# A change to a kernel

A Trainium2 kernel in raw Bass. Each change is traced through the code before it is run; then its result is given, and at the end why.

## The inputs

From the reference program:

~~~python
kernel_name = 'mk_gnn_ffn_d2_gnn_r8_5c246f'
~~~

The reference program's inputs, by name, type and shape:

~~~text
x: float32 [6250, 256]
src: int32 [206250]
dst: int32 [206250]
edge_weight: float32 [206250]
L0_gnn_W: float32 [256, 256]
L0_ffn_router_w1: float32 [256, 128]
L0_ffn_router_b1: float32 [128]
L0_ffn_router_w2: float32 [128, 6]
L0_ffn_router_b2: float32 [6]
L0_ffn_expert_w1: float32 [6, 256, 256]
L0_ffn_expert_b1: float32 [6, 256]
L0_ffn_expert_w2: float32 [6, 256, 256]
L0_ffn_expert_b2: float32 [6, 256]
L0_ffn_expert_w3: float32 [6, 256, 256]
L0_ffn_expert_b3: float32 [6, 256]
L1_gnn_W: float32 [2, 128, 256]
L1_gnn_b: float32 [2, 128]
L1_gnn_a: float32 [2, 256]
L1_ffn_gate_w: float32 [256, 16]
L1_ffn_gate_b: float32 [16]
L1_ffn_w1: float32 [16, 256, 512]
L1_ffn_b1: float32 [16, 512]
L1_ffn_w2: float32 [16, 512, 256]
L1_ffn_b2: float32 [16, 256]
L1_ffn_gamma: float32 [256]
L1_ffn_beta: float32 [256]
~~~

## The kernel

This version passes the check below. Parts that the changes do not touch are left out, as marked.

~~~python
from contextlib import ExitStack, contextmanager
import concourse.bass as bass
from concourse import mybir
ALU = mybir.AluOpType
ACT = mybir.ActivationFunctionType
AX = mybir.AxisListType
F32 = mybir.dt.float32
BF16 = mybir.dt.bfloat16
I32 = mybir.dt.int32
U8 = mybir.dt.uint8
P = 128
EPS = 1e-5
SLOPE = 0.2
N, D, EDGES = 6250, 256, 206250
NT = -(-N // P)
LAST = N - (NT - 1) * P
KD = D // P
# ... lines 18 to 20 left out
BLOCKS = -(-(LANE + NT) // P)
SLOTC = BLOCKS * P
# ... lines 23 to 29 left out
QUAD = 4
LOTS = 4
NROUND = SLOTC // (QUAD * LOTS)
assert NROUND * QUAD * LOTS == SLOTC
# ... lines 34 to 39 stand in the diff
    def enter(self, i, per, start=0):
        self.i, self.per, self.k, self.start = i, per, 0, start
# ... lines 42 to 58 left out
    def sem(name):
        own.append(nc.alloc_semaphore(name=name))
        return own[-1]
# ... lines 62 to 64 left out
def tile_rows(dram, t):
    return dram[bass.ds(t * P, P), :]
def spread(ap, n):
    return ap.unsqueeze(1).to_broadcast([ap.shape[0], n, ap.shape[1]])
def widen(ap, n):
    return ap.unsqueeze(2).to_broadcast([ap.shape[0], ap.shape[1], n])
# ... lines 71 to 73 left out
        self.first, self.last = first, last
# ... lines 75 to 112 left out
    out, at = [], 0
# ... lines 114 to 128 left out
    run = 1 << (level - 7)
# ... lines 130 to 160 left out
def sort_and_project(nc, sem, ps, c, a, dram):
# ... lines 162 to 178 left out
    with ExitStack() as ctx, stage(nc, sem) as (sem, pool_sem):
        sb = lambda n, s, d: ctx.enter_context(nc.sbuf_tensor(n, s, d))
        X, ident, tri, ones, iota, pidx = c["X"], c["ident"], c["tri"], c["ones"], c["iota"], c["pidx"]
# ... lines 182 to 213 left out
        junk = sb("junk", [P, 4, D], F32)
# ... lines 215 to 223 stand in the diff
        x_in = sem("a_x_in")
        w_in = sem("a_w_in")
        cleared = sem("a_cleared")
# ... lines 227 to 230 left out
        summed = sem("a_summed")
# ... lines 232 to 249 left out
        xn_ready = sem("a_xn_ready")
        x_turned = sem("a_x_turned")
        xT_ready = sem("a_xT_ready")
        projected = sem("a_projected")
# ... lines 254 to 260 left out
        psT = ps[:, 6 * 512:6 * 512 + D].rearrange("p (k n) -> p k n", k=KD)
# ... lines 262 to 265 left out
        at, holds = 0, []
# ... lines 267 to 274 left out
        with nc.Block() as block:
            @block.sync
            def _(sp):
# ... lines 278 to 287 left out
                sp.dma_start(X[:, 0:NT - 1, :], a["x"][0:full, :].rearrange(
# ... lines 289 to 297 stand in the diff
                        sp.dma_start(tile_rows(table, i * 2 + s), xp[:, s, :]).then_inc(stored[s], 16)
                sp.wait_ge(xp_ready, NT)
                sp.dma_start(tile_rows(table, NT - 1), xp[:, 0, :]).then_inc(stored[0], 16)
                sp.wait_ge(src_ready, 1)
                sp.dma_start(dram["sorted_src"].rearrange("(g c p) -> c g p", c=P, p=P),
                             src_b[:, :].rearrange("c (g p) -> c g p", p=P)).then_inc(src_out, 16)
# ... lines 304 to 310 stand in the diff
                               allow_small_or_imprecise_dtypes=True).then_inc(consts_set, 1)
                nc.gpsimd.iota(pidx[:, :], pattern=[[0, 1]], base=0, channel_multiplier=1,
                               allow_small_or_imprecise_dtypes=True).then_inc(consts_set, 1)
                nc.gpsimd.iota(lane_i[:, 0:1], pattern=[[0, 1]], base=0, channel_multiplier=1,
                               allow_small_or_imprecise_dtypes=True).then_inc(consts_set, 1)
                nc.gpsimd.iota(tile_no[:, :], pattern=[[1, NT]], base=0, channel_multiplier=0,
# ... lines 317 to 322 stand in the diff
                pool.wait_ge(pool_done, 2)
                nc.gpsimd.affine_select(out=ident[:, :], in_=ident[:, :], compare_op=ALU.not_equal, fill=1.0,
                                        base=0, pattern=[[-1, P]], channel_multiplier=1).then_inc(consts_set, 1)
# ... lines 326 to 328 left out
            def _(dve):
                steps = Count()
                def link(ins):
                    ins.then_inc(dve_done, 1)
                    dve.wait_ge(dve_done, steps.next())
                nc.vector.memset(lane_src[96:P, LANE_LAST:LANE], NT * P).then_inc(pads_set, 1)
# ... lines 335 to 341 stand in the diff
                nc.vector.memset(key[:, LANE:SLOTC], KEY_BASE | NT << TILE_BIT | NOWHERE).then_inc(key_set, 1)
                dve.wait_ge(consts_set, 8)
                link(nc.vector.tensor_scalar(edge_of[:, :], edge_of[:, :], 0.5, None, ALU.add))
# ... lines 345 to 444 left out
            @block.scalar
# ... lines 446 to 452 stand in the diff
                        act.wait_ge(lane_signed, b - DVE_COUNTS - 1)
# ... lines 454 to 586 left out
    _, tiles = nc.values_load_multi_w_load_instructions(
        tid[0:1, bass.ds(quad * QUAD, QUAD)], engines=[engine], min_val=0, max_val=NT,
        skip_runtime_bounds_check_because="the keys hold tiles up to NT")
# ... lines 590 to 592 left out
        sb = lambda n, s, d: ctx.enter_context(nc.sbuf_tensor(n, s, d))
        X, iota, tid = c["X"], c["iota"], c["tid"]
        place = sb("b_place", [P, LOTS, QUAD], I32)
        rows = sb("b_rows", [P, LOTS, QUAD, D], F32)
        spot = sb("b_spot", [P, LOTS, QUAD, P], F32)
        placed = sem("b_placed")
        rows_in = [pool_sem(f"b_rows_in{q}") for q in range(LOTS)]
        spot_ready = sem("b_spot_ready")
        scaled = sem("b_scaled")
        summed = sem("b_summed")
        added = sem("b_added")
        turn = sem("b_turn")
# ... lines 605 to 607 left out
            def _(pool):
                def gather(i, q, first):
                    pool.wait_ge(placed, i * LOTS + (q + 1))
                    if not first:
                        pool.wait_ge(summed, i * (LOTS * QUAD) + (q + 1 - LOTS) * QUAD)
                    pool.sem_inc(turn, 1)
                    for k in range(QUAD):
                        nc.gpsimd.indirect_dma_start(
                            rows[:, q, k, :], None, dram["table0"][:, :],
                            bass.IndirectOffsetOnAxis(place[:, q, k:k + 1], 0)).then_inc(rows_in[q], 16)
                quads(pool, gather)
# ... lines 619 to 633 left out
                def add(i, q, very_first=False):
                    tiles = tiles_of(nc, mybir.EngineType.DVE, tid, i * LOTS + q)
                    for k in range(QUAD):
                        dve.wait_ge(summed, (i * LOTS + q) * QUAD + (k + 1))
                        if not very_first or k > 0:
                            dve.wait_ge(added, (i * LOTS + q) * QUAD + k)
                        dve.sem_inc(turn, 1)
                        at = X[:, bass.ds(tiles[k], 1), :].rearrange("p a d -> p (a d)")
                        nc.vector.tensor_tensor(at, at, bank[q % 2 * QUAD + k][:, 0:D], ALU.add).then_inc(added, 1)
# ... lines 643 to 672 left out
            def _(act):
                def scale(i, q, first):
                    act.wait_ge(rows_in[q], (i + 1) * (16 * QUAD))
                    act.sem_inc(turn, 1)
                    for k in range(QUAD):
                        nc.scalar.activation(rows[:, q, k, :], rows[:, q, k, :], ACT.Copy,
                                             scale=c["w"][:, bass.ds((i * LOTS + q) * QUAD + k, 1)]
                                             ).then_inc(scaled, 1)
                quads(act, scale)
            @block.tensor
            def _(pe):
                def total(i, q, first):
                    pe.wait_ge(spot_ready, i * LOTS + (q + 1))
                    for k in range(QUAD):
                        pe.wait_ge(scaled, (i * LOTS + q) * QUAD + (k + 1))
                        if not first or q >= 2:
                            pe.wait_ge(added, (i * LOTS + q - 2) * QUAD + (k + 1))
                        pe.sem_inc(turn, 1)
                        nc.tensor.matmul(bank[q % 2 * QUAD + k][:, 0:D], spot[:, q, k, :], rows[:, q, k, :],
                                         start=True, stop=True).then_inc(summed, 1)
                quads(pe, total)
# ... lines 694 to 696 left out
MOE = [
    {"E": 6, "widths": [D, 256, 256, D], "ring": 4, "ahead": 2, "blocks": blocks_of(6, 4), "softmax": True,
     "router_w1": "L0_ffn_router_w1", "router_b1": "L0_ffn_router_b1", "router_w2": "L0_ffn_router_w2",
     "router_b2": "L0_ffn_router_b2", "w": ["L0_ffn_expert_w1", "L0_ffn_expert_w2", "L0_ffn_expert_w3"],
     "b": ["L0_ffn_expert_b1", "L0_ffn_expert_b2"], "b_last": "L0_ffn_expert_b3"},
    {"E": 16, "widths": [D, 512, D], "ring": 3, "ahead": 1, "blocks": blocks_of(16, 3), "softmax": False,
# ... lines 703 to 709 stand in the diff
def before(s, ring):
    same = [q for q in range(LOT) if q % ring == s % ring]
    return s - ring if s >= ring else same[-1] - LOT
def after(engine, sem, count):
    if not isinstance(count, int) or count > 0:
        engine.wait_ge(sem, count)
# ... lines 716 to 748 left out
def route(nc, sem, bank, c, a, dram, layer, m):
    E = m["E"]
    L = layer
    hidden = "router_w1" in m
# ... lines 753 to 759 stand in the diff
        xn = sb("xn", [P, LOT, D], F32)
        xT = sb("xT", [P, LOT, KD, P], F32)
        w1 = sb("w1", [P, KD, P], F32)
# ... lines 763 to 767 left out
        tmp = sb("tmp", [P, NT, E], F32)
        hot = [sb(f"hot{k}", [P, NT, E], F32) for k in range(2)]
# ... lines 770 to 774 left out
        run = sb("run", [P, 6, E], F32)
# ... lines 776 to 781 left out
        w_in = sem(f"r{L}_w_in")
# ... lines 783 to 786 left out
        turn = sem(f"r{L}_turn")
        xn_ready = sem(f"r{L}_xn_ready")
        xn_out = [sem(f"r{L}_xn_out{s}") for s in range(LOT)]
        x_turned = sem(f"r{L}_x_turned")
        xT_ready = sem(f"r{L}_xT_ready")
# ... lines 792 to 797 left out
        counted = sem(f"r{L}_counted")
        summed = sem(f"r{L}_summed")
# ... lines 800 to 802 left out
        RT, RH = 3, 2
        psT = [bank[r][:, 0:D].rearrange("p (k n) -> p k n", k=KD) for r in range(RT)]
# ... lines 805 to 807 left out
        NW = 4 if hidden else 2
        H_LAG, LOGIT_LAG = 1, (3 if hidden else 2)
        with nc.Block() as block:
# ... lines 811 to 824 left out
                        sp.dma_start(tile_rows(dram["xn"], i * LOT + s), xn[:, s, :]).then_inc(xn_out[s], 16)
# ... lines 826 to 833 left out
            def _(pool):
                nc.gpsimd.iota(eno[:, :, :], pattern=[[0, NT], [1, E]], base=-1000, channel_multiplier=0,
                               allow_small_or_imprecise_dtypes=True).then_inc(consts_set, 1)
                nc.gpsimd.iota(block_no[:, :], pattern=[[0, 1]], base=0, channel_multiplier=1,
                               allow_small_or_imprecise_dtypes=True).then_inc(consts_set, 1)
            @block.vector
            def _(dve):
                steps = Count()
                def link(ins):
                    ins.then_inc(dve_done, 1)
                    dve.wait_ge(dve_done, steps.next())
# ... lines 845 to 881 left out
# ... lines 882 to 890 stand in the diff
                link(nc.vector.tensor_reduce(run[:, 0, :], member[:, :, :], AX.X, ALU.add))
# ... lines 892 to 942 left out
            def _(pe):
                pe.wait_ge(w_in, 16 * NW)
                def bank_free(sm, i, s, ring):
                    after(pe, sm, i * LOT + (s + 1 - s % LOT + before(s % LOT, ring)))
                def turn_x(i, s):
                    pe.wait_ge(xn_ready, i * LOT + (s + 1))
                    bank_free(xT_ready, i, s, RT)
                    for k in range(KD):
                        last = nc.tensor.transpose(psT[s % RT][:, k, :], xn[:, s, k * P:(k + 1) * P], ident[:, :])
                    last.then_inc(x_turned, 1)
# ... lines 953 to 972 left out
                each_tile(pe, [(turn_x, 0)] + [(sum_h, H_LAG)] * hidden + [(sum_l, LOGIT_LAG)])
                pe.wait_ge(counted, 1)
# ... lines 975 to 980 stand in the diff
    L = layer
    BLOCKS = m["blocks"]
    BR = m["ring"]
    with ExitStack() as ctx, stage(nc, sem) as (sem, pool_sem):
        sb = lambda n, s, d: ctx.enter_context(nc.sbuf_tensor(f"e{L}_{n}", s, d))
        ident, pos, eid = c["ident"], m["pos"], m["eid"]
        W = [m["W0"]] + [sb(f"W{n}", [P, E, widths[n] // P, widths[n + 1]], F32) for n in range(1, NL)]
# ... lines 988 to 999 stand in the diff
        b_ready = sem(f"e{L}_b_ready")
        xr_in = [sem(f"e{L}_xr_in{s}") for s in range(LOT)]
        pos_ready = sem(f"e{L}_pos_ready")
        sent = [pool_sem(f"e{L}_sent{s}") for s in range(LOT)]
        all_sent = sem(f"e{L}_all_sent")
        xb_in = [sem(f"e{L}_xb_in{s}") for s in range(BR)]
        turned = sem(f"e{L}_turned")
# ... lines 1007 to 1013 stand in the diff
        psB = [psZ[n] for n in range(NL - 1)]
        ITER = BLOCKS // BR
        UNITS = [(n, s) for n in range(NL) for s in range(BR)]
        U = len(UNITS)
# ... lines 1018 to 1021 left out
        with nc.Block() as block:
            @block.sync
            def _(sp):
                for n in range(NL - 1):
# ... lines 1026 to 1064 stand in the diff
                def places(i, first):
                    for s in range(LOT):
                        if not first:
                            dve.wait_ge(sent[s], i * 32)
# ... lines 1069 to 1082 stand in the diff
                for j, (n, e) in enumerate(WPARTS):
                    act.wait_ge(sent[LOT - 1], 32 * (j + 1))
# ... lines 1085 to 1156 left out
def combine(nc, sem, bank, c, a, dram, layer, m, out=None):
    E = m["E"]
    L = layer
    final = out is not None
# ... lines 1161 to 1173 stand in the diff
        dev = sb("dev", [P, LOT], F32)
# ... lines 1175 to 1195 stand in the diff
            gamma = sb("gamma", [P, D], F32)
# ... lines 1197 to 1202 left out
        else:
            WIDE = ROW1 + 2
# ... lines 1205 to 1209 left out
            WX = sb("WX", [P, KD, WIDE], F32)
            bias = sb("bias", [1, WIDE], F32)
            bias_rows = sb("bias_rows", [P, WIDE], F32)
            xn = sb("xn", [P, LOT, D], F32)
            xT = sb("xT", [P, LOT, KD, P], F32)
            row = sb("row", [P, LOT, WIDE], F32)
# ... lines 1216 to 1227 left out
            row_ready = sem(f"c{L}_row_ready")
            ss_ready = sem(f"c{L}_ss_ready")
            row_out = [sem(f"c{L}_row_out{s}") for s in range(LOT)]
# ... lines 1231 to 1237 stand in the diff
            return w[:, s % LOT, :] if final else whole(i, s)
# ... lines 1239 to 1245 stand in the diff
                                     ).then_inc(w_in, 16)
                    def load(i, s):
                        after(sp, added, i * LOT + (s + 1 - LOT))
                        sp.dma_start(y[:, s, :], tile_rows(dram["xn"], i * LOT + s)).then_inc(xn_in[s], 16)
                    def store(i, s):
                        sp.wait_ge(tile_done, i * LOT + (s + 1))
                        t = i * LOT + s
                        if isinstance(t, int) and t == NT - 1:
# ... lines 1254 to 1260 stand in the diff
                    sp.dma_start(arow[:, :], a["L1_gnn_a"].rearrange("h (s d) -> (h s) d", s=2)).then_inc(w_in, 16)
                    sp.dma_start(brow[:, :], a["L1_gnn_b"]).then_inc(w_in, 16)
                    sp.wait_ge(b_set, 1)
                    for h in range(2):
                        sp.dma_start(bias[0:1, h * HW:h * HW + HD], a["L1_gnn_b"][h:h + 1, :]).then_inc(w_in, 16)
                    def store_row(i, s):
# ... lines 1267 to 1293 stand in the diff
                    nc.vector.memset(c["ss"][:, NT, :], 0.0)
                    nc.vector.memset(WX[:, :, :], 0.0).then_inc(wx_set, 1)
# ... lines 1296 to 1309 left out
                    for h in range(2):
                        dve.wait_ge(w_turned, h + 1)
                        nc.vector.tensor_copy(WX[:, :, h * HW:h * HW + HD], psX[:, 0:D].rearrange(
                            "p (k n) -> p k n", k=KD)).then_inc(w_ready, 1)
                    dve.wait_ge(ab_summed, 3)
                    nc.vector.tensor_copy(bias_rows[:, :], psR[0]).then_inc(w_ready, 1)
# ... lines 1316 to 1332 stand in the diff
                    nc.vector.bn_stats(stats[:, s % LOT, :], normed(i, s)).then_inc(stats_ready, 1)
                def aggregate(i, s):
# ... lines 1335 to 1363 left out
                def rows(i, s):
# ... lines 1365 to 1369 left out
                    nc.vector.tensor_tensor(row[:, q, :], psR[q % 2], bias_rows[:, :], ALU.add).then_inc(row_ready, 1)
                if final:
# ... lines 1372 to 1397 stand in the diff
                    after(act, inv_ready, i * LOT + (s + 1 - LOT))
# ... lines 1399 to 1404 left out
                def source_scores(i, s):
                    act.wait_ge(row_ready, i * LOT + (s + 1))
                    act.sem_inc(turn, 1)
# ... lines 1408 to 1418 stand in the diff
                    pe.wait_ge(a_ready, 2)
# ... lines 1420 to 1427 left out
                    for h in range(2):
                        pe.wait_ge(w_ready, 2 + h)
                        for k in range(KD):
                            last = nc.tensor.transpose(psX[:, k * P:(k + 1) * P], W[:, h, k * P:(k + 1) * P],
                                                       ident[:, :])
# ... lines 1433 to 1472 stand in the diff
        iota, pidx, tid = c["iota"], c["pidx"], c["tid"]
        PICKS, SPLIT, MAINS = 2, 3, 4
        OCT, RING = 8, 2
        ROUNDS = SLOTC // (OCT * RING)
        assert ROUNDS * OCT * RING == SLOTC
        place = sb("place", [P, RING, OCT], I32)
        rows = sb("rows", [P, RING, OCT, ROW1], F32)
# ... lines 1480 to 1491 left out
        rows_in = [pool_sem(f"g_rows_in{q}") for q in range(RING)]
# ... lines 1493 to 1504 left out
        summed = sem("g_summed")
        added = sem("g_added")
        turn = sem("g_turn")
# ... lines 1508 to 1521 left out
            def _(sp):
                def load(i, q, first):
                    if not first:
                        sp.wait_ge(turned_ready, i * RING + (q + 1 - RING))
                        sp.sem_inc(turn, 1)
                    sp.dma_start(src_rows[:, q, :], dram["sorted_src"][bass.ds((i * RING + q) * (OCT * P), OCT * P)]
                                 .rearrange("(o n) -> o n", o=1).to_broadcast([P, OCT * P])).then_inc(src_in[q], 16)
                octs(sp, load)
# ... lines 1530 to 1592 left out
                def add(i, q, very_first):
                    tiles = tiles_at(mybir.EngineType.DVE, i * RING + q)
                    for k in range(OCT):
                        dve.wait_ge(summed, (i * RING + q) * OCT + (k + 1))
                        if not very_first or k > 0:
                            dve.wait_ge(added, (i * RING + q) * OCT + k)
                        dve.sem_inc(turn, 1)
                        at = acc[:, bass.ds(tiles[k], 1), :].rearrange("p a d -> p (a d)")
                        nc.vector.tensor_tensor(at, at, bank[k % MAINS][:, 0:2 * HW], ALU.add).then_inc(added, 1)
# ... lines 1602 to 1661 left out
                def total(i, q, first):
                    pe.wait_ge(spot_ready, i * RING + (q + 1))
                    for k in range(OCT):
                        pe.wait_ge(scaled, (i * RING + q) * OCT + (k + 1))
                        if not first or q * OCT + k >= MAINS:
                            pe.wait_ge(added, (i * RING + q) * OCT + (k + 1 - MAINS))
                        pe.sem_inc(turn, 1)
                        nc.tensor.matmul(bank[k % MAINS][:, 0:2 * HW], spot[:, q, k, :], rows[:, q, k, 0:2 * HW],
                                         start=True, stop=True).then_inc(summed, 1)
# ... lines 1671 to 1687 left out
def finish_heads(nc, sem, c, acc):
    with ExitStack() as ctx, stage(nc, sem) as (sem, pool_sem):
        sb = lambda n, s, d: ctx.enter_context(nc.sbuf_tensor(f"f_{n}", s, d))
        X = c["X"]
# ... lines 1692 to 1701 left out
        added = sem("f_added")
# ... lines 1703 to 1746 left out
def build(nc, a, out):
    with ExitStack() as ctx:
        def sb(name, shape, dt):
            return ctx.enter_context(nc.sbuf_tensor(name, shape, dt))
        def sem(name):
            return ctx.enter_context(nc.semaphore(name))
        ps = ctx.enter_context(nc.psum_tensor("ps", [P, 8 * 512], F32))
        bank = [ps[:, b * 512:(b + 1) * 512] for b in range(8)]
        dram = {
            "sorted_src": nc.dram_tensor("sorted_src", (SLOTC * P,), U8).ap(),
# ... lines 1757 to 1763 stand in the diff
            "X": sb("X", [P, NT + 1, D], F32),
            "ident": sb("ident", [P, P], F32),
            "tri": sb("tri", [P, P], F32),
            "ones": sb("ones", [P, P], F32),
            "iota": sb("iota", [P, P], F32),
            "pidx": sb("pidx", [P, 1], F32),
        }
        def moe(layer):
# ... lines 1772 to 1780 stand in the diff
                route(nc, sem, bank, c, a, dram, layer, m)
                experts(nc, sem, bank, c, a, dram, layer, m)
                combine(nc, sem, bank, c, a, dram, layer, m, out if layer == 1 else None)
        with ExitStack() as edges:
# ... lines 1785 to 1790 left out
            with nc.sbuf_tensor("acc", [P, NT + 1, 2 * HW], F32) as acc:
# ... lines 1792 to 1813 left out
~~~

## The check

Each version is built for the chip and then run in the instruction-level simulator with its race detector on. The run must end, and the outputs must be finite and agree with the reference within bounds. A version can fail by a data race, a semaphore race, a deadlock, NaN or inf, wrong values, a read of memory that it has not written, or a refusal by the build. The simulator fills memory that was never written with NaN and refuses most reads of bytes that still belong to an earlier tile. The race detector takes semaphore waits and drains, with what follows from them, as order. Queue order serves between TensorE's matmuls and transposes, except in the row-tile case below; on another engine it does not order a compute instruction's write after an earlier compute instruction's read, whatever the distance. It also counts as data races, when nothing orders them, two engines on one PSUM bank and 32-partition quadrant, reads included; two matmuls from different row tiles of one tiling mode into one bank and quadrant; and two Pool instructions in which different Q7 cores both read or both write the same 16 partitions, the cores being counted from each operand's start partition. A wait on an engine's compute instruction covers its earlier compute instructions. Most reads of SBUF or PSUM bytes last written under another tensor's name are refused, padding included.

## Change 1, to the kernel above

~~~diff
--- before.py
+++ after.py
@@ -34,6 +34,8 @@
 HD = D // 2
 HW = HD + 1
 ROW1 = 2 * HW + 2
+SENT = D + 1
+NOROW = 2 * NT * P
 class Count:
     def __init__(self):
         self.n, self.i, self.k = 0, None, 0
@@ -215,9 +217,10 @@
         xn = sb("xn", [P, 2, D], F32)
         xT = sb("xT", [P, KD, P], F32)
         xp = sb("xp", [P, 2, D], F32)
-        zeros = sb("zeros", [P, D], F32)
+        blank = sb("blank", [P, SENT], F32)
         pads_set = sem("a_pads_set")
         zeros_set = sem("a_zeros_set")
+        blank_set = sem("a_blank_set")
         consts_set = sem("a_consts_set")
         pool_done = sem("a_pool_done")
         edges_in = sem("a_edges_in")
@@ -289,9 +292,11 @@
                     "(t p) d -> p t d", p=P)).then_inc(x_in, 16)
                 sp.dma_start(X[0:LAST, NT - 1, :], a["x"][full:N, :]).then_inc(x_in, 16)
                 sp.dma_start(Wn[:, :, :], a["L0_gnn_W"].rearrange("(k p) d -> p k d", p=P)).then_inc(w_in, 16)
-                sp.wait_ge(zeros_set, 1)
-                sp.dma_start(dram["sent"].rearrange("(p r) d -> p r d", p=P),
-                             zeros[:, :].unsqueeze(1).to_broadcast([P, BLOCKS_MAX, D])).then_inc(cleared, 16)
+                sp.wait_ge(blank_set, 2)
+                for layer in range(2):
+                    sp.dma_start(dram["sent"][layer].rearrange("(r p) d -> p r d", p=P),
+                                 blank[:, :].unsqueeze(1).to_broadcast([P, MOE[layer]["blocks"], SENT])
+                                 ).then_inc(cleared, 16)
                 with sp.Fori(0, NT // 2) as i:
                     for s in range(2):
                         sp.wait_ge(xp_ready, i * 2 + s + 1)
@@ -304,7 +309,7 @@
                 sp.wait_ge(src_out, 16)
                 sp.wait_ge(stored[0], 16 * (NT - NT // 2))
                 sp.wait_ge(stored[1], 16 * (NT // 2))
-                sp.wait_ge(cleared, 16)
+                sp.wait_ge(cleared, 32)
             @block.gpsimd
             def _(pool):
                 nc.gpsimd.iota(iota[:, :], pattern=[[1, P]], base=0, channel_multiplier=0,
@@ -317,6 +322,9 @@
                                allow_small_or_imprecise_dtypes=True).then_inc(consts_set, 1)
                 nc.gpsimd.iota(edge_of[:, :], pattern=[[-1, BUCKETS]], base=0, channel_multiplier=0,
                                allow_small_or_imprecise_dtypes=True).then_inc(consts_set, 1)
+                nc.gpsimd.memset(blank[:, 0:D], 0.0).then_inc(blank_set, 1)
+                nc.gpsimd.iota(blank[:, D:SENT], pattern=[[0, 1]], base=NOROW, channel_multiplier=1,
+                               allow_small_or_imprecise_dtypes=True).then_inc(blank_set, 1)
                 nc.gpsimd.memset(ident[:, :], 0.0).then_inc(pool_done, 1)
                 nc.gpsimd.memset(tri[:, :], 1.0).then_inc(pool_done, 1)
                 nc.gpsimd.memset(ones[:, :], 1.0).then_inc(consts_set, 1)
@@ -335,7 +343,6 @@
                 nc.vector.memset(lane_dst[96:P, LANE_LAST:LANE], 0).then_inc(pads_set, 1)
                 nc.vector.memset(w[96:P, LANE_LAST:LANE], 0.0).then_inc(pads_set, 1)
                 nc.vector.memset(X[:, NT - 1:NT + 1, :], 0.0).then_inc(pads_set, 1)
-                nc.vector.memset(zeros[:, :], 0.0).then_inc(zeros_set, 1)
                 nc.vector.memset(eps[:, :], EPS).then_inc(zeros_set, 1)
                 nc.vector.memset(w[:, LANE:SLOTC], 0.0).then_inc(key_set, 1)
                 key = key_buf[0].bitcast(I32)
@@ -446,7 +453,7 @@
             def _(act):
                 act.wait_ge(w_turned, 1)
                 nc.scalar.activation(WT[:, :, :], psW, ACT.Copy).then_inc(w_ready, 1)
-                act.wait_ge(zeros_set, 3)
+                act.wait_ge(zeros_set, 2)
                 act.wait_ge(tile_ready, 1)
                 for b in range(DVE_COUNTS, BUCKETS):
                     if b >= DVE_COUNTS + 2:
@@ -703,7 +710,6 @@
      "router_w2": "L1_ffn_gate_w", "router_b2": "L1_ffn_gate_b", "w": ["L1_ffn_w1", "L1_ffn_w2"],
      "b": ["L1_ffn_b1"], "b_last": "L1_ffn_b2"},
 ]
-BLOCKS_MAX = max(m["blocks"] for m in MOE)
 LOT = 7
 NLOT = NT // LOT
 assert NLOT * LOT == NT
@@ -753,7 +759,7 @@
     with ExitStack() as ctx, stage(nc, sem) as (sem, pool_sem):
         sb = lambda n, s, d: ctx.enter_context(nc.sbuf_tensor(f"r{L}_{n}", s, d))
         X, ident, tri, ones = c["X"], c["ident"], c["tri"], c["ones"]
-        gates, gates_by, pos, eid = m["gates"], m["gates_by"], m["pos"], m["eid"]
+        gates, pos, eid = m["gates"], m["pos"], m["eid"]
         stats = sb("stats", [P, LOT, 6], F32)
         moments = sb("moments", [P, LOT, 2], F32)
         mr = sb("mr", [P, NT, 2], F32)
@@ -882,9 +888,6 @@
                 link(nc.vector.tensor_scalar(top[:, 3, :], top[:, 2, :], 1.0, None, ALU.add))
                 link(nc.vector.reciprocal(gates[:, 0, :], top[:, 3, :]))
                 link(nc.vector.tensor_tensor(gates[:, 1, :], gates[:, 0, :], top[:, 2, :], ALU.mult))
-                link(nc.vector.tensor_tensor(tmp[:, :, :], hot[0][:, :, :], widen(gates[:, 0, :], E), ALU.mult))
-                link(nc.vector.tensor_tensor(gates_by[:, :, :], hot[1][:, :, :], widen(gates[:, 1, :], E), ALU.mult))
-                link(nc.vector.tensor_tensor(gates_by[:, :, :], gates_by[:, :, :], tmp[:, :, :], ALU.add))
                 for k in range(2):
                     link(nc.vector.tensor_copy(member[:, :, k * NT:(k + 1) * NT],
                                                hot[k][:, :, :].rearrange("p t e -> p e t")))
@@ -975,6 +978,11 @@
                 nc.tensor.matmul(psC[:, 0:E], tri[:, :], run[:, 0, :], start=True, stop=True)
                 nc.tensor.matmul(psC[:, E:2 * E], ones[:, :], run[:, 0, :], start=True,
                                  stop=True).then_inc(summed, 1)
+def experts_of(nc, engine, eid, at, n, E):
+    _, experts = nc.values_load_multi_w_load_instructions(
+        eid[0:1, bass.ds(at, n)], engines=[engine], min_val=0, max_val=E - 1,
+        skip_runtime_bounds_check_because="the expert of a block is clipped to the last one when it is made")
+    return experts
 def experts(nc, sem, bank, c, a, dram, layer, m):
     E, widths = m["E"], m["widths"]
     NL = len(widths) - 1
@@ -988,12 +996,18 @@
         B = [sb(f"B{n}", [P, E, widths[n + 1] // P], F32) for n in range(NL - 1)]
         NB = [E * widths[n + 1] // P for n in range(NL - 1)]
         brow = [sb(f"brow{n}", [NB[n], P], F32) for n in range(NL - 1)]
-        xr = sb("xr", [P, max(LOT, 2 * BR), D], F32)
+        wide = max(widths[1:-1])
+        pool_ring = sb("pool_ring", [P, max(LOT * 2 * SENT, BR * (SENT + 2 * D + wide))], F32)
+        ids = sb("ids", [P, NT, 2], F32)
+        slot = sb("slot", [P, BR], I32)
         pos_ring = sb("pos_ring", [P, LOT, 2], I32)
-        xb, y = xr[:, 0:BR, :], xr[:, BR:2 * BR, :]
+        ring_of = lambda at, n, d: pool_ring[:, at:at + n * d].rearrange("p (n d) -> p n d", d=d)
+        xr = pool_ring[:, 0:LOT * 2 * SENT].rearrange("p (s k d) -> p s k d", k=2, d=SENT)
+        xb, y = ring_of(0, BR, SENT), ring_of(BR * SENT, BR, D)
+        last_b = ring_of(BR * (SENT + D), BR, D)
+        z = ring_of(BR * (SENT + 2 * D), BR, wide)
         widest = max(widths)
         hT = sb("hT", [P, BR, widest // P, P], F32)
-        z = sb("z", [P, BR, max(widths[1:-1])], F32)
         w_in = [sem(f"e{L}_w_in{n}") for n in range(NL)]
         b_in = sem(f"e{L}_b_in")
         b_turned = sem(f"e{L}_b_turned")
@@ -1007,7 +1021,10 @@
         hT_ready = sem(f"e{L}_hT_ready")
         summed = sem(f"e{L}_summed")
         z_ready = sem(f"e{L}_z_ready")
-        y_out = [sem(f"e{L}_y_out{s}") for s in range(BR)]
+        y_out = [pool_sem(f"e{L}_y_out{s}") for s in range(BR)]
+        bl_in = [sem(f"e{L}_bl_in{s}") for s in range(BR)]
+        ids_set = sem(f"e{L}_ids_set")
+        slot_ready = sem(f"e{L}_slot_ready")
         turn = sem(f"e{L}_turn")
         psT = [bank[s] for s in range(BR)]
         psZ = [bank[BR + s] for s in range(BR)]
@@ -1026,39 +1043,50 @@
                     sp.dma_start(brow[n][:, :], a[m["b"][n]].rearrange("e (k p) -> (e k) p", p=P)).then_inc(b_in, 16)
                 with sp.Fori(0, NLOT) as i:
                     for s in range(LOT):
-                        sp.wait_ge(pos_ready, i * LOT + (s + 1))
-                        sp.dma_start(xr[:, s, :], tile_rows(dram["xn"], i * LOT + s)).then_inc(xr_in[s], 16)
+                        sp.wait_ge(pos_ready, (i * LOT + (s + 1)) * 2)
+                        sp.dma_start(xr[:, s, :, 0:D], tile_rows(dram["xn"], i * LOT + s).unsqueeze(1).to_broadcast(
+                            [P, 2, D])).then_inc(xr_in[s], 16)
                 sp.wait_ge(all_sent, 1)
-                def load(b, s):
-                    sp.dma_start(xb[:, s, :], tile_rows(dram["sent"], b)).then_inc(xb_in[s], 16)
-                def store(i, s):
-                    sp.wait_ge(z_ready, i * U + ((NL - 1) * BR + s + 1))
-                    sp.dma_start(tile_rows(dram["made"], i * BR + s), y[:, s, :]).then_inc(y_out[s], 16)
+                def load(b, s, expert):
+                    sp.dma_start(xb[:, s, :], tile_rows(dram["sent"][L], b)).then_inc(xb_in[s], 16)
+                    sp.dma_start(last_b[:, s, :], a[m["b_last"]][bass.ds(expert, 1), :].to_broadcast([P, D])
+                                 ).then_inc(bl_in[s], 16)
+                es = experts_of(nc, mybir.EngineType.SP, eid, 0, BR, E)
                 for s in range(BR):
-                    load(s, s)
+                    load(s, s, es[s])
                 with sp.Fori(0, ITER - 1) as i:
+                    es = experts_of(nc, mybir.EngineType.SP, eid, i * BR + BR, BR, E)
                     for s in range(BR):
                         sp.wait_ge(turned, i * U + (s + 1))
-                        load(i * BR + (BR + s), s)
-                    for s in range(BR):
-                        store(i, s)
-                for s in range(BR):
-                    store(ITER - 1, s)
-                for s in range(BR):
-                    sp.wait_ge(y_out[s], 16 * ITER)
+                        sp.wait_ge(z_ready, i * U + ((NL - 1) * BR + s + 1))
+                        sp.sem_inc(turn, 1)
+                        load(i * BR + (BR + s), s, es[s])
             @block.gpsimd
             def _(pool):
+                nc.gpsimd.iota(ids[:, :, :], pattern=[[P, NT], [NT * P, 2]], base=0, channel_multiplier=1,
+                               allow_small_or_imprecise_dtypes=True).then_inc(ids_set, 1)
                 with pool.Fori(0, NLOT) as i:
                     for s in range(LOT):
                         pool.wait_ge(xr_in[s], i * 16 + 16)
+                        pool.wait_ge(pos_ready, (i * LOT + (s + 1)) * 2)
                         pool.sem_inc(turn, 1)
                         for k in range(2):
                             nc.gpsimd.indirect_dma_start(
-                                dram["sent"][:, :], bass.IndirectOffsetOnAxis(pos_ring[:, s, k:k + 1], 0),
-                                xr[:, s, :], None).then_inc(sent[s], 16)
+                                dram["sent"][L][:, :], bass.IndirectOffsetOnAxis(pos_ring[:, s, k:k + 1], 0),
+                                xr[:, s, k, :], None).then_inc(sent[s], 16)
                 for s in range(LOT):
                     pool.wait_ge(sent[s], 32 * NLOT)
                 pool.sem_inc(all_sent, 1)
+                with pool.Fori(0, ITER) as i:
+                    for s in range(BR):
+                        pool.wait_ge(slot_ready, i * BR + (s + 1))
+                        pool.wait_ge(z_ready, i * U + ((NL - 1) * BR + s + 1))
+                        pool.sem_inc(turn, 1)
+                        nc.gpsimd.indirect_dma_start(
+                            dram["back"][:, :], bass.IndirectOffsetOnAxis(slot[:, s:s + 1], 0),
+                            y[:, s, :], None).then_inc(y_out[s], 16)
+                for s in range(BR):
+                    pool.wait_ge(y_out[s], 16 * ITER)
             @block.vector
             def _(dve):
                 pos_by_tile = pos[:, :, :].rearrange("p k t -> p t k")
@@ -1069,14 +1097,26 @@
                             dve.sem_inc(turn, 1)
                         nc.vector.tensor_copy(pos_ring[:, s, :], pos_by_tile[:, bass.ds(i * LOT + s, 1), :].rearrange(
                             "p a k -> p (a k)")).then_inc(pos_ready, 1)
+                        nc.vector.tensor_copy(xr[:, s, :, D:SENT], ids[:, bass.ds(i * LOT + s, 1), :].rearrange(
+                            "p a k -> p k a")).then_inc(pos_ready, 1)
+                dve.wait_ge(ids_set, 1)
                 peeled(dve, NLOT, places)
                 def body(i, first):
                     for u, (n, s) in enumerate(UNITS):
+                        if n == 1:
+                            dve.wait_ge(xb_in[s], i * 16 + 16)
+                            if not first:
+                                dve.wait_ge(y_out[s], i * 16)
+                            dve.sem_inc(turn, 1)
+                            nc.vector.tensor_copy(slot[:, s:s + 1], xb[:, s, D:SENT]).then_inc(slot_ready, 1)
                         dve.wait_ge(summed, i * U + (u + 1))
-                        if n == NL - 1 and not first:
-                            dve.wait_ge(y_out[s], i * 16)
-                        to = y[:, s, :] if n == NL - 1 else z[:, s, 0:widths[n + 1]]
-                        nc.vector.tensor_copy(to, psZ[s][:, 0:widths[n + 1]]).then_inc(z_ready, 1)
+                        if n == NL - 1:
+                            dve.wait_ge(bl_in[s], i * 16 + 16)
+                            nc.vector.tensor_tensor(y[:, s, :], psZ[s][:, 0:D], last_b[:, s, :],
+                                                    ALU.add).then_inc(z_ready, 1)
+                        else:
+                            nc.vector.tensor_copy(z[:, s, 0:widths[n + 1]], psZ[s][:, 0:widths[n + 1]]
+                                                  ).then_inc(z_ready, 1)
                 peeled(dve, ITER, body)
             @block.scalar
             def _(act):
@@ -1161,13 +1201,8 @@
     with ExitStack() as ctx, stage(nc, sem) as (sem, pool_sem):
         sb = lambda n, s, d: ctx.enter_context(nc.sbuf_tensor(f"c{L}_{n}", s, d))
         X, ident, ones = c["X"], c["ident"], c["ones"]
-        gates, gates_by, pos = m["gates"], m["gates_by"], m["pos"]
-        pos_ring = sb("pos_ring", [P, LOT, 2], I32)
+        gates = m["gates"]
         yr = sb("yr", [P, LOT, 2, D], F32)
-        bl = sb("bl", [E, D], F32)
-        gT = sb("gT", [E, LOT, P], F32)
-        gs = sb("gs", [P, LOT, E], F32)
-        diag = sb("diag", [P, LOT, 2, P], F32)
         eps = sb("eps", [P, 1], F32)
         stats = sb("stats", [P, LOT, 6], F32)
         moments = sb("moments", [P, LOT, 2], F32)
@@ -1175,21 +1210,14 @@
         rstd = sb("rstd", [P, LOT], F32)
         eps_set = sem(f"c{L}_eps_set")
         w_in = sem(f"c{L}_w_in")
-        pos_ready = sem(f"c{L}_pos_ready")
-        rows_in = [pool_sem(f"c{L}_rows_in{s}") for s in range(LOT)]
-        gs_ready = sem(f"c{L}_gs_ready")
-        turned = sem(f"c{L}_turned")
-        gT_ready = sem(f"c{L}_gT_ready")
-        summed = sem(f"c{L}_summed")
-        diag_ready = sem(f"c{L}_diag_ready")
+        rows_in = [sem(f"c{L}_rows_in{s}") for s in range(LOT)]
+        half = sem(f"c{L}_half")
         added = sem(f"c{L}_added")
         stats_ready = sem(f"c{L}_stats_ready")
         var_ready = sem(f"c{L}_var_ready")
         dev_ready = sem(f"c{L}_dev_ready")
         inv_ready = sem(f"c{L}_inv_ready")
         turn = sem(f"c{L}_turn")
-        psG = bank[0]
-        psB = [bank[1 + r][:, 0:D] for r in range(2)]
         if final:
             y = sb("y", [P, LOT, D], F32)
             w = sb("w", [P, LOT, D], F32)
@@ -1231,7 +1259,7 @@
             psT = [bank[3 + r][:, 0:D].rearrange("p (k n) -> p k n", k=KD) for r in range(2)]
             psR = [bank[5 + r][:, 0:WIDE] for r in range(2)]
             psX = bank[7]
-        NW = 3 if final else 6
+        NW = 2 if final else 5
         def whole(i, s):
             return X[:, bass.ds(i * LOT + s, 1), :].rearrange("p a d -> p (a d)")
         def normed(i, s):
@@ -1239,7 +1267,10 @@
         with nc.Block() as block:
             @block.sync
             def _(sp):
-                sp.dma_start(bl[:, :], a[m["b_last"]]).then_inc(w_in, 16)
+                def load_rows(i, s):
+                    after(sp, added, i * LOT + (s + 1 - LOT))
+                    sp.dma_start(yr[:, s, :, :], dram["back"][0:NOROW, :].rearrange("(k n) d -> n k d", k=2)[
+                        bass.ds((i * LOT + s) * P, P), :, :]).then_inc(rows_in[s], 16)
                 if final:
                     for t, name in ((gamma, "L1_ffn_gamma"), (beta, "L1_ffn_beta")):
                         sp.dma_start(t[:, :], a[name].rearrange("(o d) -> o d", o=1).to_broadcast([P, D])
@@ -1254,7 +1285,7 @@
                             sp.dma_start(out[t * P:N, :], X[0:LAST, t, :]).then_inc(stored, 16)
                         else:
                             sp.dma_start(tile_rows(out, t), whole(i, s)).then_inc(stored, 16)
-                    each_tile(sp, [(load, 0), (store, LOT)])
+                    each_tile(sp, [(load, 0), (load_rows, 0), (store, LOT)])
                     sp.wait_ge(stored, 16 * NT)
                 else:
                     sp.dma_start(W[:, :, :], a["L1_gnn_W"].rearrange("h d f -> d h f")).then_inc(w_in, 16)
@@ -1267,27 +1298,11 @@
                         sp.wait_ge(row_ready, i * LOT + (s + 1))
                         sp.dma_start(tile_rows(dram["table1"], i * LOT + s), row[:, s % LOT, 0:ROW1]
                                      ).then_inc(row_out[s % LOT], 16)
-                    each_tile(sp, [(store_row, 0)])
+                    each_tile(sp, [(load_rows, 0), (store_row, LOT)])
                     for s in range(LOT):
                         sp.wait_ge(row_out[s], 16 * NLOT)
-            @block.gpsimd
-            def _(pool):
-                with pool.Fori(0, NLOT) as i:
-                    for s in range(LOT):
-                        pool.wait_ge(pos_ready, i * LOT + (s + 1))
-                        pool.sem_inc(turn, 1)
-                        for k in range(2):
-                            nc.gpsimd.indirect_dma_start(
-                                yr[:, s, k, :], None, dram["made"][:, :],
-                                bass.IndirectOffsetOnAxis(pos_ring[:, s, k:k + 1], 0)).then_inc(rows_in[s], 16)
             @block.vector
             def _(dve):
-                pos_by_tile = pos[:, :, :].rearrange("p k t -> p t k")
-                def place(i, s):
-                    nc.vector.tensor_copy(pos_ring[:, s % LOT, :], pos_by_tile[:, bass.ds(i * LOT + s, 1), :].rearrange(
-                        "p a k -> p (a k)")).then_inc(pos_ready, 1)
-                for s in range(LOT):
-                    place(0, s)
                 nc.vector.memset(eps[:, :], EPS).then_inc(eps_set, 1)
                 if not final:
                     nc.vector.memset(bias[:, :], 1.0).then_inc(b_set, 1)
@@ -1316,17 +1331,22 @@
                     dve.wait_ge(w_ready, 5)
                 else:
                     dve.wait_ge(w_in, 16 * NW)
-                def add(i, s):
+                def add_first(i, s):
                     q = s % LOT
-                    dve.wait_ge(summed, i * LOT + (s + 1))
-                    dve.sem_inc(turn, 1)
-                    place(i, s + LOT)
+                    dve.wait_ge(rows_in[q], (i + s // LOT) * 16 + 16)
                     if final:
                         dve.wait_ge(xn_in[q], (i + s // LOT) * 16 + 16)
                         after(dve, scaled, i * LOT + (s + 1 - LOT))
                     dve.sem_inc(turn, 1)
-                    nc.vector.tensor_tensor(normed(i, s), psB[q % 2], y[:, q, :] if final else whole(i, s),
-                                            ALU.add).then_inc(added, 1)
+                    nc.vector.scalar_tensor_tensor(normed(i, s), yr[:, q, 0, :], gates[:, 0, bass.ds(i * LOT + s, 1)],
+                                                   y[:, q, :] if final else whole(i, s),
+                                                   ALU.mult, ALU.add).then_inc(half, 1)
+                def add(i, s):
+                    q = s % LOT
+                    dve.wait_ge(half, i * LOT + (s + 1))
+                    dve.sem_inc(turn, 1)
+                    nc.vector.scalar_tensor_tensor(normed(i, s), yr[:, q, 1, :], gates[:, 1, bass.ds(i * LOT + s, 1)],
+                                                   normed(i, s), ALU.mult, ALU.add).then_inc(added, 1)
                 def take_stats(i, s):
                     dve.wait_ge(added, i * LOT + (s + 1))
                     dve.sem_inc(turn, 1)
@@ -1372,26 +1392,10 @@
                     ends = [(shift, 9), (scale, 8), (invert, 7), (center, 7)]
                 else:
                     ends = [(rows, 13), (norm, 9), (invert, 8)]
-                each_tile(dve, ends + [(aggregate, 6), (take_stats, 5), (add, 4)])
+                each_tile(dve, ends + [(aggregate, 6), (take_stats, 5), (add, 4), (add_first, 3)])
             @block.scalar
             def _(act):
                 act.wait_ge(eps_set, 1)
-                def gates_of(i, s):
-                    after(act, turned, i * LOT + (s + 1 - LOT))
-                    act.sem_inc(turn, 1)
-                    nc.scalar.activation(gs[:, s, :], gates_by[:, bass.ds(i * LOT + s, 1), :].rearrange(
-                        "p a e -> p (a e)"), ACT.Copy).then_inc(gs_ready, 1)
-                def spread_gates(i, s):
-                    after(act, summed, i * LOT + (s + 1 - LOT))
-                    act.sem_inc(turn, 1)
-                    for k in range(2):
-                        last = nc.scalar.activation(diag[:, s % LOT, k, :], ident[:, :], ACT.Copy,
-                                                    scale=gates[:, k, bass.ds(i * LOT + s, 1)])
-                    last.then_inc(diag_ready, 1)
-                def gates_turned(i, s):
-                    act.wait_ge(turned, i * LOT + (s + 1))
-                    after(act, summed, i * LOT + (s + 1 - LOT))
-                    nc.scalar.activation(gT[:, s % LOT, :], psG[0:E, 0:P], ACT.Copy).then_inc(gT_ready, 1)
                 def root(i, s):
                     q = s % LOT
                     act.wait_ge(var_ready, i * LOT + (s + 1))
@@ -1408,11 +1412,11 @@
                     nc.scalar.activation(c["ss"][:, bass.ds(i * LOT + s, 1), :].rearrange("p a h -> p (a h)"),
                                          row[:, s % LOT, ROW1:WIDE], ACT.Copy).then_inc(ss_ready, 1)
                 ends = [(root, 6)] if final else [(source_scores, 15), (x_copied, 11), (root, 7)]
-                each_tile(act, ends + [(spread_gates, 2), (gates_turned, 2), (gates_of, 0)])
-            @block.tensor
-            def _(pe):
-                pe.wait_ge(w_in, 16 * NW)
-                if not final:
+                each_tile(act, ends)
+            if not final:
+                @block.tensor
+                def _(pe):
+                    pe.wait_ge(w_in, 16 * NW)
                     nc.tensor.transpose(psX[:, 0:4], arow[:, :], ident[0:4, 0:4]).then_inc(a_turned, 1)
                     pe.wait_ge(a_ready, 1)
                     nc.tensor.transpose(psX[:, 0:2], brow[:, :], ident[0:2, 0:2]).then_inc(b_turned, 1)
@@ -1433,40 +1437,24 @@
                         last.then_inc(w_turned, 1)
                     nc.tensor.matmul(psR[0], ones[0:1, :], bias[0:1, :], start=True, stop=True).then_inc(ab_summed, 1)
                     pe.wait_ge(w_ready, 5)
-                def bank_free(sm, i, s, ring):
-                    after(pe, sm, i * LOT + (s + 1 - s % LOT + before(s % LOT, ring)))
-                def turn_gates(i, s):
-                    pe.wait_ge(gs_ready, i * LOT + (s + 1))
-                    bank_free(gT_ready, i, s, 1)
-                    nc.tensor.transpose(psG[0:E, 0:P], gs[:, s % LOT, :], ident[:, :]).then_inc(turned, 1)
-                def total(i, s):
-                    q = s % LOT
-                    pe.wait_ge(gT_ready, i * LOT + (s + 1))
-                    bank_free(added, i, s, 2)
-                    nc.tensor.matmul(psB[q % 2], gT[:, q, :], bl[:, :], start=True, stop=False)
-                    pe.wait_ge(diag_ready, i * LOT + (s + 1))
-                    pe.wait_ge(rows_in[q], (i + s // LOT) * 32 + 32)
-                    for k in range(2):
-                        last = nc.tensor.matmul(psB[q % 2], diag[:, q, k, :], yr[:, q, k, :], start=False,
-                                                stop=(k == 1))
-                    last.then_inc(summed, 1)
-                def turn_x(i, s):
-                    q = s % LOT
-                    pe.wait_ge(xn_ready, i * LOT + (s + 1))
-                    bank_free(xT_ready, i, s, 2)
-                    for k in range(KD):
-                        last = nc.tensor.transpose(psT[q % 2][:, k, :], xn[:, q, k * P:(k + 1) * P], ident[:, :])
-                    last.then_inc(x_turned, 1)
-                def project(i, s):
-                    q = s % LOT
-                    pe.wait_ge(xT_ready, i * LOT + (s + 1))
-                    bank_free(row_ready, i, s, 2)
-                    for k in range(KD):
-                        last = nc.tensor.matmul(psR[q % 2], xT[:, q, k, :], WX[:, k, :], start=(k == 0),
-                                                stop=(k == KD - 1))
-                    last.then_inc(projected, 1)
-                ends = [] if final else [(project, 12), (turn_x, 10)]
-                each_tile(pe, ends + [(total, 3), (turn_gates, 1)])
+                    def bank_free(sm, i, s, ring):
+                        after(pe, sm, i * LOT + (s + 1 - s % LOT + before(s % LOT, ring)))
+                    def turn_x(i, s):
+                        q = s % LOT
+                        pe.wait_ge(xn_ready, i * LOT + (s + 1))
+                        bank_free(xT_ready, i, s, 2)
+                        for k in range(KD):
+                            last = nc.tensor.transpose(psT[q % 2][:, k, :], xn[:, q, k * P:(k + 1) * P], ident[:, :])
+                        last.then_inc(x_turned, 1)
+                    def project(i, s):
+                        q = s % LOT
+                        pe.wait_ge(xT_ready, i * LOT + (s + 1))
+                        bank_free(row_ready, i, s, 2)
+                        for k in range(KD):
+                            last = nc.tensor.matmul(psR[q % 2], xT[:, q, k, :], WX[:, k, :], start=(k == 0),
+                                                    stop=(k == KD - 1))
+                        last.then_inc(projected, 1)
+                    each_tile(pe, [(project, 12), (turn_x, 10)])
 def gather_heads(nc, sem, bank, c, dram, acc):
     with ExitStack() as ctx, stage(nc, sem) as (sem, pool_sem):
         sb = lambda n, s, d: ctx.enter_context(nc.sbuf_tensor(f"g_{n}", s, d))
@@ -1757,7 +1745,8 @@
             "table0": nc.dram_tensor("table0", (NT * P, D), F32).ap(),
             "table1": nc.dram_tensor("table1", (NT * P, ROW1), F32).ap(),
             "xn": nc.dram_tensor("dram_xn", (NT * P, D), F32).ap(),
-            "sent": nc.dram_tensor("dram_sent", (BLOCKS_MAX * P, D), F32).ap(),
+            "sent": [nc.dram_tensor(f"dram_sent{n}", (MOE[n]["blocks"] * P, SENT), F32).ap() for n in range(2)],
+            "back": nc.dram_tensor("dram_back", (NOROW + P, D), F32).ap(),
             "eid": nc.dram_tensor("dram_eid", (P,), I32).ap(),
         }
         c = {
@@ -1772,9 +1761,7 @@
             with ExitStack() as inner:
                 m = dict(MOE[layer])
                 tensor = lambda n, s, d: inner.enter_context(nc.sbuf_tensor(f"m{layer}_{n}", s, d))
-                dram["made"] = nc.dram_tensor(f"dram_made{layer}", (m["blocks"] * P, D), F32).ap()
                 m["gates"] = tensor("gates", [P, 2, NT], F32)
-                m["gates_by"] = tensor("gates_by", [P, NT, m["E"]], F32)
                 m["pos"] = tensor("pos", [P, 2, NT + LOT], I32)
                 m["eid"] = tensor("eid", [1, P], I32)
                 m["W0"] = tensor("W0", [P, m["E"], D // P, m["widths"][1]], F32)
~~~

### Trace

1. The diff, hunk by hunk.
- Constants: `SENT` = 257, `NOROW` = 2·49·128 = 12544.
- Sort stage: `zeros` gives way to `blank` [P, 257], with a new `blank_set`. SP clears two `sent` tensors, `cleared` becomes 32, and ACT's `zeros_set` wait becomes 2.
- Route: `gates_by` goes.
- Experts, memory: new `experts_of`; `pool_ring` holds xr, xb, y, last_b and z; new `ids`, `slot`, `bl_in`, `slot_ready`.
- Experts, work: SP loads sent blocks and bias rows. Pool scatters `y` to `back`. DVE fills the id column, copies the slot and adds the bias.
- Combine: the Pool gather and the gate matmuls go. SP loads `yr` from `back`, DVE runs two `scalar_tensor_tensor`, and SP's list becomes `[(load_rows, 0), (store_row, LOT)]` (non-final).
- Build: `sent` per layer, `back` of NOROW+128 rows.

2. Blank. Pool writes columns 0:256 and column 256, each with +1 on `blank_set`; SP waits for 2. Row r·128+p gets id 12544+p. The two DMAs give 32, which `wait_ge(cleared, 32)` meets. One `zeros_set` increment is deleted and ACT's wait drops from 3 to 2, so the counts match.

3. Sending. Per tile DVE makes two increments of `pos_ready`; SP waits `(i * LOT + (s + 1)) * 2`, giving 2 for tile 0 and 98 for tile 48. SP writes columns 0:D and DVE column D, which are disjoint bytes. Pool waits for `xr_in[s]` and `pos_ready`, so all 257 columns are written before the scatter. On reuse, DVE's `sent[s]` wait at i·32 precedes both copies, and SP follows DVE. `dve.wait_ge(ids_set, 1)` is issued before `peeled(dve, NLOT, places)` runs the body. That part closes.

4. Does the alias of xr with xb, y, z and last_b race? SP waits `all_sent` before it loads, and Pool raises that after every `sent[s]` reaches 32·7. The writes of z and y follow `summed`, which depends on those loads. All views carry the name `pool_ring`. Closed.

5. Experts ring. `load` for the next round overwrites xb and last_b after `turned` at i·U+s+1 and `z_ready` of the last unit. The slot copy stands earlier on DVE, so that wait covers it. `y` and `slot` are rewritten only after DVE's `y_out[s]` wait at i·16, issued at n == 1, which is at or before the last unit for NL = 3 and NL = 2. Each slot's load needs only the previous round's units up to that slot's last one, so no cycle arises here.

6. Do scatters to `back` collide? Real ids are unique. Padding rows of any block carry 12544+p, so two consecutive blocks with padding on the same partition write the same row, and Pool has no `y_out` wait between `s` and `s + 1`. Within one DMA the indices are unique. The Trainium skill's DMA page says nothing orders two DMAs except a completion semaphore. Those rows lie outside `back[0:NOROW, :]`, so no value depends on them. Two padded blocks in a row are plausible at the tail, and a race can be counted there if the detector follows indirect row addresses; the printed lines do not settle that. It remains a possible B.

7. Combine arithmetic. `back` rows k·6272+token are read as [P, 2, D]. `half` orders the second `scalar_tensor_tensor` after the first. `rows_in[q]` waits 16 in the first round and 112 in the last. `yr` is reloaded only after `added` for the tile seven earlier, and that instruction also covers the read of `yr[:, q, 0, :]`. NW drops by the removed `bl` load, 6 to 5 and 3 to 2. This closes.

8. Does SP's new stage list let both sides progress? The body of `each_tile` is left out. Its uses fix the meaning: the second number is a lag in tiles, since data-later stages have the larger lags (add_first 3, add 4, take_stats 5, aggregate 6, invert 8, norm 9, rows 13). Previously Pool issued the gathers, and SP held only `(store_row, 0)`, so a blocked store delayed no input. Now both sit on one queue.

9. Run layer 0 by hand. SP steps 0 to 6 issue load_rows(0) to load_rows(6). Step 7: load_rows(7) waits `added` ≥ 1, which DVE supplies with add(0) at its step 4. Then store_row(0) runs `sp.wait_ge(row_ready, i * LOT + (s + 1))`, that is `row_ready` ≥ 1. SP stops here with tiles 0 to 7 loaded.

10. `row_ready` 1 comes from rows(0), which DVE reaches at step 13. Step 10 runs add_first(7), which has its data. Step 11 runs add_first(8), waiting `rows_in[1]` ≥ (1 + 0)·16 + 16 = 32, or the same number written with s = 8 at i = 0. Slot 1 has only one load, tile 1, so the value is 16. Tile 8 is SP's step 8, behind the blocked store_row(0). DVE cannot pass step 11, so rows(0) at step 13 never issues.

11. Could the other order within a step save it? With store before load at SP step 7, fewer tiles are loaded. With rows first inside a DVE step, step 13 still follows step 11. In general rows(k) needs add_first through tile k+9, while SP has loaded only k+7. Nothing else loads `yr`, and no other engine increments `row_ready`. The cycle is SP store → DVE rows → DVE add_first → SP load.

12. Final layer for comparison: shift has lag 9, so store(k) needs add_first only through k+5 with loads through k+7 issued. That list progresses. The failure belongs to layer 0 alone.

13. Weighing. The cycle of steps 9 to 11 holds on every schedule once layer 0 reaches combine. The padding collision of step 6 comes earlier in the program, but depends on how indirect writes are tracked and on tail blocks being in flight together. The forecast is a hang in the first combine, with SP on `row_ready` and DVE on `rows_in[1]`.

Verdict before the run: it deadlocks (chance of passing: 6 in 100).

### Result

The version failed with a data race.

~~~text
RaceCondition: Single-core race (core 0)
WRITE(dram_back) without proper synchronization with prior op WRITE(dram_back) that updates e0_y_out0 to 16, but this WRITE only waited on e0_y_out0 >= 0 since its last clear or decrement (49 increments before that are not counted). Both are SDMA packets (numbered per (queue, engine) ring, over the whole run, in the order their producers registered them): prior is packet #1762 on SWDGE queue 0 (qPoolDynamic) engine 1; current is packet #1763 on SWDGE queue 0 (qPoolDynamic) engine 1: same ring (engine 1), but no packet from #1762 up to (not including) #1763 carries DMB or WB, and a bit on the l [cut]
Prior Instruction I-7152 :  PL DMACopy out=[dt.float32@dram_back_set:[[256, 12672], [1, 256]]] in=[dt.float32@e0_pool_ring_set+1028:[[4100, 128], [1, 256]], dt.int32@e0_slot_set:[[4, 128], [1, 1]], R[Pool_last_index_7150]] queue=qPoolDynamic mode=Copy oob_is_err=True cce_op=AluOpType.bypass single_packet=False ant_dge_precooked=False  update:S[e0_y_out0]+=16
Current Instruction I-7162 :  PL DMACopy out=[dt.float32@dram_back_set:[[256, 12672], [1, 256]]] in=[dt.float32@e0_pool_ring_set+1284:[[4100, 128], [1, 256]], dt.int32@e0_slot_set+1:[[4, 128], [1, 1]], R[Pool_last_index_7160]] queue=qPoolDynamic mode=Copy oob_is_err=True cce_op=AluOpType.bypass single_packet=False ant_dge_precooked=False  update:S[e0_y_out1]+=16
~~~

## Trying a fix

Step 6 found it: I-7152 and I-7162 write padding rows of `dram_back` as packets #1762 and #1763, the latter having waited only `e0_y_out0` >= 0. The message is cut. Each scatter needs its completion awaited before the next. Steps 9 to 11's hang, still hidden, also needs a longer `store_row` lag.

~~~diff
--- before.py
+++ after.py
@@ -1086,4 +1086,5 @@
                             dram["back"][:, :], bass.IndirectOffsetOnAxis(slot[:, s:s + 1], 0),
                             y[:, s, :], None).then_inc(y_out[s], 16)
+                        pool.wait_ge(y_out[s], i * 16 + 16)
                 for s in range(BR):
                     pool.wait_ge(y_out[s], 16 * ITER)
@@ -1299,5 +1300,5 @@
                         sp.dma_start(tile_rows(dram["table1"], i * LOT + s), row[:, s % LOT, 0:ROW1]
                                      ).then_inc(row_out[s % LOT], 16)
-                    each_tile(sp, [(load_rows, 0), (store_row, LOT)])
+                    each_tile(sp, [(load_rows, 0), (store_row, 13)])
                     for s in range(LOT):
                         sp.wait_ge(row_out[s], 16 * NLOT)
~~~

Pool now waits for all 16 increments of each scatter, so no two writes of a padding row are in flight. With lag 13, loads through k+13 precede store k, while DVE's `rows` needs only k+9; load k+13 needs `added` for tile k+6, reached at DVE step k+10. The waits bring no new increments. The left-out `each_tile` and the waits inside `rows` are the main risk, then some fault in combine not yet reached. Chance of passing: 80 in 100.

The patched version passed the check.

The run confirms that the two patched lines together pass; neither was tested alone, and the patched version was not run on a chip. The new wait orders more than needed: Pool holds back scatters of disjoint real rows too, giving up their overlap. "Each scatter needs its completion awaited" is too strong, since a separate set of `P` padding rows for each block in flight would do; the DMA page asks that the indices within one scatter differ too. The `y_out` loop after Pool's `Fori` is now redundant. Lag 13 rests on the left-out `each_tile`.

## Why change 1 failed

Two DMAs that may be in flight together must write different rows, or the second must be ordered after the first one's completion, as by a wait on its full completion count. The Trainium skill's DMA page names that count as the ordering a kernel author has between two DMAs. Before the change SP stored each block of `y` to its own `tile_rows` of `made`, so no row was shared.

On a chip this pair should do no harm: combine reads only `dram["back"][0:NOROW, :]`, so it does not matter which padding write lands.

The second fault has its own rule: on one queue, a store that blocks must stand behind every load that the engine making its data waits for before it makes them. Before the change Pool issued the gathers, so SP's `store_row` held up no input.

The trace in hindsight. Step 6 found the fault, two consecutive scatters that share a padding row, then left it as "a possible B" because the detector might not follow indirect rows. Step 13 ranked the later hang above it. What should have decided it: the scatters run in `experts`, before `combine`, and the id column of `blank` is one column broadcast to all blocks, with no `y_out` wait between slots. Steps 6 and 13 also looked for the collision among tail blocks. The message has the prior scatter bring `e0_y_out0` to 16, which is slot 0's first scatter, and slot 1's packet follows it directly on the ring, so the reported pair is blocks 0 and 1. The message names no row; real ids are unique, so the shared rows can only be padding rows, and how these two blocks come to hold padding rests on left-out lines. The detector does follow indirect rows: the scatters into `sent` had no wait between them in the passing version either, and they were not reported.

The hang of steps 8 to 11 was never run: the race stopped the failing version first, and the patched version changed the lag in the same try. Its arithmetic holds on the lags as the trace read them, with `store_row` at `LOT` = 7 against `rows` at 13. The pass at lag 13 agrees with that reading but does not prove it, and `each_tile` itself is not printed.

To carry over. When a scatter sends padding to dump rows, check that those rows differ within one scatter, and that they also differ between all scatters in flight or that those scatters are ordered one after the other, as by a wait on the full completion count. Unordered writes to one row are reported even where nothing reads it.
